# A change to a kernel

A Trainium2 kernel in raw Bass. Each change is traced through the code before it is run; then its result is given, and at the end why.

## The inputs

The reference program's inputs, by name, type and shape:

~~~text
x: float32 [4, 1024, 256]
ctx_1024: float32 [4, 77, 256]
mask_Bx1xSxS2_if1: int32 [4, 1, 1024, 77]
L0_attn_Wq: float32 [256, 256]
L0_attn_Wk: float32 [256, 256]
L0_attn_Wv: float32 [256, 256]
L0_attn_Wf1: float32 [256, 16]
L0_attn_Wf2: float32 [16, 256]
L0_attn_Wg: float32 [256, 16]
L0_attn_Wo1: float32 [256, 16]
L0_attn_Wo2: float32 [16, 256]
L0_attn_ln_w: float32 [256]
L0_attn_Wout: float32 [256, 256]
L0_xattn_Wq: float32 [256, 256]
L0_xattn_Wk: float32 [256, 256]
L0_xattn_Wv: float32 [256, 256]
L0_xattn_Wo: float32 [256, 256]
L0_xattn_bo: float32 [256]
L0_ffn_centroids: float32 [8, 256]
L0_ffn_routing_bias: float32 [8]
L0_ffn_Wfc_r: float32 [8, 1024, 256]
L0_ffn_Wproj_r: float32 [8, 256, 1024]
L0_ffn_Wfc_sh: float32 [2, 1024, 256]
L0_ffn_Wproj_sh: float32 [2, 256, 1024]
~~~

## The kernel

This version passes the check below. Parts that the changes do not touch are left out, as marked.

~~~python
from contextlib import ExitStack
import concourse.bass as bass
from concourse import mybir
F32 = mybir.dt.float32
I32 = mybir.dt.int32
ALU = mybir.AluOpType
ACT = mybir.ActivationFunctionType
AX = mybir.AxisListType
B, N, D = 4, 1024, 256
H, HD = 16, 16
SK = 77
NSH, NR, F = 2, 8, 1024
NE = NSH + NR
P = 128
KC = D // P
FG = F // P
W = B * P
TILES = N // P
QH = 4
HV, HC = 8, 4
CH = 2
NV = 2 * CH
NCH = 32
SB = CH * NCH
NSB = N // SB
R = P // SB
Q = P // NCH
# ... lines 28 to 33 stand in the diff
MAX_PASSES = W // P
LN_EPS = 1e-5
# ... lines 36 to 41 left out
MOVES = 2 * B
# ... lines 43 to 47 left out
EXPERTS = range(NE)
LATE = NE - 5
STEP = 8
ROUTE = 25
def decoder_layer(nc, x, xT, ctxT, mask, wkv, wqr, wf1, wf2, wg, wo1, wo2, ln_w, wout,
                  cqT, ckT, cvT, coT, cbo, centT, rbias, wfcT, wpT, out):
    with ExitStack() as ctx:
        def sb(name, shape, dt=F32):
            return ctx.enter_context(nc.sbuf_tensor(name, shape, dt))
        def sem(name):
            return ctx.enter_context(nc.semaphore(name))
        ident, twice = sb("ident", [P, P]), sb("twice", [P, P])
        before, ones = sb("before", [P, P]), sb("ones", [P, P])
# ... lines 61 to 66 left out
        w_kv = sb("w_kv", [P, KC, 2 * D])
        w_q = sb("w_q", [P, KC, D])
        w_f1 = sb("w_f1", [P, KC, HD])
        low_rank = sb("low_rank", [4 * HD + 1, D])
        w_f2, w_o2, c_bo = low_rank[0:HD], low_rank[2 * HD:3 * HD], low_rank[4 * HD:4 * HD + 1]
        w_g = sb("w_g", [P, KC, H])
        w_o1 = sb("w_o1", [P, KC, HD])
        w_out = sb("w_out", [P, KC, D])
        lnw = sb("lnw", [P, KC])
# ... lines 76 to 82 stand in the diff
        x1 = sb("x1", [P, B, D])
        xtf = sb("xtf", [P, KC, W])
        qT = sb("qT", [P, KC, W])
        imask = sb("imask", [P, B, SK], I32)
        cap = sb("cap", [P, B, SK])
        probs = sb("probs", [P, B, H, SK])
        least = sb("least", [P, B, H])
# ... lines 90 to 96 stand in the diff
        gate = sb("gate", [P, B, D])
        x2 = x1
        xo1T = qT[2 * HD:3 * HD, 0]
        o_rows = sb("o_rows", [P, B, D])
# ... lines 101 to 103 left out
        chosen = sb("chosen", [P, B + 1, NR])
# ... lines 105 to 110 left out
        first_row = sb("first_row", [P, NR])
        row_of = sb("row_of", [P, 2, B])
        rows = sb("rows", [P, 2, 2, B], I32)
# ... lines 114 to 120 stand in the diff
        hT = sb("hT", [P, FG // 2, W])
        hR = hT[:, 0:2].rearrange("p a (g n) -> p (a g) n", n=P)
        xg_rows = sb("xg_rows", [P, D])
        xg = sb("xg", [P, KC, P])
        y = sb("y", [P, D])
        y_back = sb("y_back", [P, 2, B, D])
# ... lines 127 to 134 stand in the diff
        beta = sb("beta", [P, CH, H])
        zp = sb("zp", [P, CH, D])
# ... lines 137 to 140 left out
        coef = sb("coef", [P, CH, H, NV])
# ... lines 142 to 150 left out
        osum = sb("osum", [P, NCH, CH, HV])
        otm = sb("otm", [P, CH, H, 2, HV])
        ps = ctx.enter_context(nc.psum_tensor("ps", [P, 8, 512], F32))
        in_rows = [nc.dram_tensor(f"in_rows{i}", (REGION * P, D), F32, kind="Internal").ap() for i in range(2)]
        out_rows = [nc.dram_tensor(f"out_rows{i}", (REGION * P, D), F32, kind="Internal").ap() for i in range(2)]
# ... lines 156 to 168 stand in the diff
         gelu_done, y_ps, y_sb, y_stored, y_complete, gathered, combined, rows_zeroed) = map(sem, """
            attn_w_in xattn_w_in ctx_in xt_in expert_in0 expert_in1 tile_in mask_in o_stored out_stored
# ... lines 171 to 177 stand in the diff
            y_complete gathered combined rows_zeroed""".split())
        expert_in, expert_used = (expert_in0, expert_in1), (expert_used0, expert_used1)
        ln_stats, ln_seen, ln_mv, ln_rstd, ln_out = ([sem(f"{what}{kind}") for kind in range(4)] for what in
                                                     ("stats", "stats_seen", "mv", "rstd", "norm"))
        LN_GATE, LN_1, LN_2, LN_3 = range(4)
# ... lines 183 to 189 left out
        def row(v):
            return v.rearrange("(a n) -> a n", a=1)
        def later(sb_at):
            return not isinstance(sb_at, int) or sb_at > 0
# ... lines 194 to 203 left out
        def _(sp):
# ... lines 205 to 223 left out
            def store_tile(m):
                sp.wait_ge(ln_out[LN_3], m * B + B)
                sp.dma_start(one(out, m).rearrange("m g b d -> g (m b) d"), y_out[:, :, :]).then_inc(out_stored, 16)
# ... lines 227 to 234 left out
            def period(p, m=None, f=None, load=None, bound=False, stored=None, ahead=R, stores=(None,) * R):
                def xt(j):
# ... lines 237 to 253 left out
                used(f, LATE + 3)
                used(f, LATE + 4)
# ... lines 256 to 269 stand in the diff
                if not bound:
                    used(m, 4)
                elif m < TILES - 1:
                    used(m, 8)
                    used(m, 9)
            sp.sem_inc(o_stored, 1)
            sp.sem_inc(out_stored, 1)
            load_xt(0)
            for dst, src in ((w_f1, wf1), (w_g, wg), (w_kv, wkv), (w_q, wqr)):
                sp.dma_start(dst[:, :, :], chunked(src)).then_inc(attn_w_in, 16)
            sp.dma_start(w_f2, wf2).then_inc(attn_w_in, 16)
            for b in range(B):
                sp.dma_start(hT[:, 0:KC, b * SK:(b + 1) * SK], chunked(ctxT[b])).then_inc(ctx_in, 16)
            sp.dma_start(hT[:, 2].rearrange("p (c n) -> p c n", c=KC), chunked(ckT)).then_inc(ctx_in, 16)
            sp.dma_start(hT[:, 3].rearrange("p (c n) -> p c n", c=KC), chunked(cvT)).then_inc(ctx_in, 16)
            load_xt(1)
            load_tile(0)
            for dst, src in ((c_q[:, :, :], cqT), (c_o[:, :, :], coT), (cent[:, :, 0], centT), (cent[:, :, 1], centT), (w_o1[:, :, :], wo1), (w_out[:, :, :], wout)):
# ... lines 288 to 294 stand in the diff
            sp.wait_ge(pool_const, 1)
            for dst in (*in_rows, *out_rows):
                sp.dma_start(dst.rearrange("(p r) d -> p r d", p=P), o_rows[:, 0:1].to_broadcast([P, REGION, D])
# ... lines 298 to 305 left out
            period(8, 7, bound=True, stored=6, ahead=0)
            store_tile(7)
            sp.wait_ge(out_stored, 16 * TILES + 1)
# ... lines 309 to 333 stand in the diff
                        i = nc.tensor.transpose(ps[:, A0 + c, b * P:(b + 1) * P], src[:, b, c * P:(c + 1) * P], ident[:, :])
# ... lines 335 to 347 left out
            def project_rows(n):
                pe.wait_ge(ln_out[LN_GATE], n * B + B)
# ... lines 350 to 356 left out
            def queries(m):
                pe.wait_ge(ln_out[LN_1], m * B + B)
# ... lines 359 to 366 left out
            def scores(m):
                for b in range(B):
                    for two in range(2):
                        if b:
                            pe.wait_ge(sc_sb, m * (2 * B) + (2 * b + two - 1))
                        for half in range(2):
                            for j in range(2):
                                rows = slice(QK * HD * (2 * two + j), QK * HD * (2 * two + j + 1))
                                i = mm(ps[:, (UP, A0)[two] + j, half * QK * SK:(half + 1) * QK * SK],
                                       qT[rows, half, b * P:(b + 1) * P], keys[rows, half, b].rearrange("p h k -> p (h k)"),
# ... lines 377 to 383 stand in the diff
                        pe.wait_ge(eT_sb, m * (4 * B) + (nth - len(TURNED) + 1))
                    for h in range(QH):
                        i = nc.tensor.transpose(ps[0:SK, TURNED[nth % len(TURNED)], h * P:(h + 1) * P], probs[:, b, q * QH + h], ident[:, :])
                    i.then_inc(eT_ps, 1)
            def weigh_values(m, b):
                pe.wait_ge(eT_sb, m * (4 * B) + (4 * b + 4))
                for h in range(H):
                    rows = slice(h % 8 // 2 * 2 * HD, (h % 8 // 2 + 1) * 2 * HD)
                    i = mm(ps[rows, WEIGHED[h // 8], b * P:(b + 1) * P], vals[:, b, h], eT[0:SK, h], start=h % 2 == 0, stop=h % 2 == 1,
# ... lines 393 to 398 stand in the diff
                    o = ps[:, A0 + b // 2, (b % 2) * D:(b % 2 + 1) * D]
                    mm(o, ones[4 * HD:4 * HD + 1, :], c_bo, start=True, stop=False)
                    for c in range(KC):
                        i = mm(o, xtf[:, c, b * P:(b + 1) * P], c_o[:, c], start=False, stop=c == KC - 1)
                i.then_inc(wo_ps, 1)
            def router(m):
# ... lines 405 to 415 stand in the diff
                mm(count_ps, before[:, :], chosen[:, :, :].rearrange("g b e -> g (b e)"), start=True, stop=False)
                for b in range(B):
# ... lines 418 to 423 stand in the diff
                if e == 0:
                    pe.wait_ge(x2T_sb, m * 2 + 2)
                def up(g):
                    pe.wait_ge(sh_gelu, m * (2 * FG) + (e * FG + g + 1))
                    for c in range(KC):
                        ins = mm(ps[:, UP + g % 2, :], fc[:, par, c, g * P:(g + 1) * P], x2T[:, c],
                                 start=c == 0, stop=c == KC - 1)
                    ins.then_inc(sh_ps, 1)
                def down(g):
# ... lines 433 to 451 stand in the diff
                edges = [pe.value_load(bounds[0:1, e - NSH:e - NSH + 1], min_val=0, max_val=TILES * MAX_ALL)
# ... lines 453 to 461 left out
            def routed(m, e, lo, hi):
                par = e % 2
                pe.wait_ge(expert_in[par], m * (16 * NE) + 32 * (e // 2 + 1))
# ... lines 465 to 481 left out
                pe.wait_ge(y_ps, hi + 1)
                pe.sem_inc(expert_used[par], 1)
# ... lines 484 to 494 stand in the diff
                    if f is not None and e > LATE:
                        drained(f, bounds_of[e][0])
                    part()
                    if f is not None:
# ... lines 499 to 509 stand in the diff
                def start():
# ... lines 511 to 518 stand in the diff
                def attend():
                    if m is not None:
                        banks_read(1)
# ... lines 522 to 524 left out
                def weigh():
# ... lines 526 to 528 left out
                    if m is not None:
# ... lines 530 to 544 stand in the diff
                    if bound and preps == Q:
# ... lines 546 to 552 stand in the diff
                    banks_read(3)
                    gate_rows(upcoming - FIRST_BOUND)
                if m is not None:
                    own = EXPERTS[NSH:] if bound else EXPERTS[NSH:LATE]
                    bounds_of = load_bounds(m, own)
                    first_rows(m, bounds_of[NSH][0])
# ... lines 559 to 581 stand in the diff
                           hT[:, 3, c * D:(c + 1) * D], start=c == 0, stop=c == KC - 1)
                i.then_inc(ctx_v_ps, 1)
            pe.wait_ge(xattn_w_in, 10 * 16)
# ... lines 585 to 593 left out
            period(8, 7, bound=True, preps=0)
# ... lines 595 to 614 stand in the diff
                    fn(dst[:, c], ps[:, A0 + c, :], ACT.Copy, scale=scale).then_inc(done, 1)
            def gate_rows(n):
                out_of_banks(xtf, gx_ps, gx_sb, n)
                act.wait_ge(xo1_ps, n + 1)
                fn(xo1T, ps[2 * HD:3 * HD, A0, :], ACT.Copy).then_inc(xo1_sb, 1)
                act.wait_ge(gate_ps, n + 1)
                fn(halves(gate[:, :, :]), ps[:, A0:A0 + 2, :], ACT.Sigmoid).then_inc(gate_sb, 1)
# ... lines 622 to 635 left out
            def exponentials(m, b):
                act.wait_ge(min_done, m * B + (b + 1))
                for h in range(H):
                    i = fn(probs[:, b, h], probs[:, b, h], ACT.Exp, bias=least[:, b, h:h + 1], scale=-1.0,
                           accum_out=weight_sum[:, b, h:h + 1])
                i.then_inc(exp_done, 1)
            def turn_weights(m, b):
                for q in range(H // QH):
                    nth = b * (H // QH) + q
# ... lines 645 to 663 stand in the diff
                fn(w_tok[:, m % 2, 1], rone[:, 4], ACT.Sigmoid, scale=-1.0).then_inc(w_done, 1)
            def shared(m, e, between=lambda: None):
                for g in range(FG):
                    act.wait_ge(sh_ps, m * (2 * FG) + (e * FG + g + 1))
                    fn(hT[:, g % 4], ps[:, UP + g % 2, :], ACT.Gelu).then_inc(sh_gelu, 1)
                    if g == 3:
                        between()
            def load_bounds(m, experts):
                act.wait_ge(bounds_done, m + 1)
                act.sem_inc(bounds_seen_act, 1)
# ... lines 674 to 678 left out
            def rows_turned(m, n):
                act.wait_ge(turn_ps, n)
                fn(xg[:, :, :].rearrange("p c n -> p (c n)"), ps[:, UP, 0:KC * P], ACT.Copy).then_inc(xg_sb, 1)
# ... lines 682 to 686 left out
            def routed_experts(m, experts, before=()):
                base, bounds_of = load_bounds(m, experts)
                if experts[0] == NSH:
                    first_rows(m, base)
                for i, e in enumerate(experts):
                    if i < len(before):
                        before[i]()
                    routed(m, e, base, *bounds_of[e])
                return bounds_of[experts[-1]][1]
            def routed(m, e, base, lo, hi):
                fn(tiny[:, :], tiny[:, :], ACT.Gelu).then_inc(warm, 1)
                with act.If(lo < hi), act.Fori(lo, hi) as n:
# ... lines 699 to 707 left out
                    act.wait_ge(y_stored, n * 16 + 1)
# ... lines 709 to 776 stand in the diff
                fn(w_out[:, c], w_out[:, c], ACT.Copy, scale=lnw[:, c:c + 1]).then_inc(wout_scaled, 1)
# ... lines 778 to 786 left out
        def _(pool):
# ... lines 788 to 793 left out
            def scatter(m, i):
                k, b = divmod(i, B)
# ... lines 796 to 804 stand in the diff
                    pool.wait_ge(y_complete, m + 1)
                    if m:
                        pool.wait_ge(combined, m * MOVES)
# ... lines 808 to 812 left out
            def preparations(sb_at):
# ... lines 814 to 820 left out
                def k_square():
                    pool.wait_ge(kv_sb, sb_at * CH + CH)
# ... lines 823 to 864 left out
            def prepare(sb_at, i, op):
                if i:
                    pool.wait_ge(prep_pool, prep_before(sb_at) + i)
                op().then_inc(prep_pool, 1)
            def steps(sb_at, keep, following=True, jobs=()):
                ops = list(enumerate(preparations(sb_at + 1))) if following else []
                first = PREP_FROM_SECOND if sb_at % R else PREP_FROM_KEPT if keep else PREP_FROM
                def output_terms(c):
                    pool.wait_ge(copied, (sb_at - KEEP) * NCH + (c + 1))
                    tt(oprod[:, c % 2], SE_out[:, c % 2].unsqueeze(1).to_broadcast([P, CH, HV, EH]),
                       rec_q[:, c].unsqueeze(2).to_broadcast([P, CH, HV, EH]), ALU.mult).then_inc(o_terms, 1)
# ... lines 876 to 887 left out
            def const(ins):
                nonlocal consts
                consts += 1
                ins.then_inc(pool_set, 1)
            def ordered():
                pool.wait_ge(pool_set, consts)
# ... lines 894 to 900 stand in the diff
                                     allow_small_or_imprecise_dtypes=True))
# ... lines 902 to 952 left out
        def _(dve):
            tt = nc.vector.tensor_tensor
            red = nc.vector.tensor_reduce
            def due(t, first, count, at_once=1):
                return [i for i in range(count) if first + i // at_once == t]
# ... lines 958 to 976 left out
            def caps(t, m):
                if t == 0:
                    dve.wait_ge(mask_in, m * 16 + 16)
                    nc.vector.tensor_scalar(cap[:, :, :], imask[:, :, :], 0.0, -HUGE, ALU.not_equal, ALU.mult).then_inc(cap_half, 1)
# ... lines 981 to 983 left out
            def bound_rows(t, n, at):
                for a in due(t, at["gated"], 2, 2):
                    dve.wait_ge(gate_sb, n + 1)
                    dve.wait_ge(o_stored, n * (R * CH * B * 16) + ((FIRST_BOUND * R + R - KEEP) * CH * B * 16 + 1))
                    tt(halves(att)[:, a], halves(o_rows[:, :, :])[:, a], halves(gate[:, :, :])[:, a], ALU.mult).then_inc(gated, 1)
                layer_norm(t, at[LN_GATE], LN_GATE, n, att, att, (gated, n * 2 + 2))
                add_banks(t, at["x_plus"], xin[:, :, :], (wout_ps, n + 1), x_plus)
            def minima(t, m, at):
                for i in due(t, at, 2 * B, 2):
                    b = i // 2
                    if i % 2 == 0:
                        dve.wait_ge(cap_done, m + 1)
                        dve.wait_ge(sc_sb, m * (2 * B) + (2 * b + 2))
                        tt(probs[:, b], probs[:, b], cap[:, b].unsqueeze(1).to_broadcast([P, H, SK]), ALU.max).then_inc(capped, 1)
# ... lines 998 to 1011 stand in the diff
                index = index8[:, :].unsqueeze(1).to_broadcast([P, B, NR])
# ... lines 1013 to 1015 left out
                def then(ins):
                    nonlocal n
                    n += 1
                    ins.then_inc(route, 1)
                def after():
                    dve.wait_ge(route, m * ROUTE + n)
# ... lines 1022 to 1076 left out
                    after()
                    copy(rows[:, m % 2], row_of[:, :, :]).then_inc(rows_done, 1)
# ... lines 1079 to 1084 stand in the diff
                    layer_norm(t, at[LN_1], LN_1, m, xin[:, :, :], x1[:, :, :], (x_plus, n * 2 + 2))
# ... lines 1086 to 1093 stand in the diff
                    if t == at["routing"] + lag:
                        routing(m, part)
            def combine(t, m, at):
                if t == at:
                    dve.wait_ge(acc_sb, m * 2 + 3)
                    dve.wait_ge(w_done, m * 2 + 2)
                    dve.wait_ge(gathered, (m + 1) * (MOVES * 16))
                    for k in range(2):
                        for b in range(B):
                            if k:
                                dve.wait_ge(combined, m * MOVES + b + 1)
                            nc.vector.scalar_tensor_tensor(y_out[:, b], y_back[:, k, b], w_tok[:, m % 2, k, b:b + 1], y_out[:, b],
                                                           ALU.mult, ALU.add).then_inc(combined, 1)
# ... lines 1107 to 1180 left out
            def last_outputs(sb_at):
# ... lines 1182 to 1185 left out
                for i in range(CH):
                    ins = nc.vector.transpose(otm[:, i].rearrange("p h a v -> p v (h a)"), osum[:, :, i].rearrange("p n v -> p v n"))
# ... lines 1188 to 1235 left out
            for t in range(2):
                combine(t, 7, 0)
# ... lines 1238 to 1245 stand in the diff
           L0_ffn_Wproj_sh):
# ... lines 1247 to 1269 left out
~~~

## The check

Each version is built for the chip and then run in the instruction-level simulator with its race detector on. The run must end, and the outputs must be finite and agree with the reference within bounds. A version can fail by a data race, a semaphore race, a deadlock, NaN or inf, wrong values, a read of memory that it has not written, or a refusal by the build. The simulator fills memory that was never written with NaN and refuses most reads of bytes that still belong to an earlier tile. The race detector takes semaphore waits and drains, with what follows from them, as order. Queue order serves between TensorE's matmuls and transposes, except in the row-tile case below; on another engine it does not order a compute instruction's write after an earlier compute instruction's read, whatever the distance. It also counts as data races, when nothing orders them, two engines on one PSUM bank and 32-partition quadrant, reads included; two matmuls from different row tiles of one tiling mode into one bank and quadrant; and two Pool instructions in which different Q7 cores both read or both write the same 16 partitions, the cores being counted from each operand's start partition. A wait on an engine's compute instruction covers its earlier compute instructions. Most reads of SBUF or PSUM bytes last written under another tensor's name are refused, padding included.

## Change 1, to the kernel above

~~~diff
--- before.py
+++ after.py
@@ -28,6 +28,7 @@
 O_FIRST = (3 * N - N) // 3
 KEEP = O_FIRST // SB
 FIRST_BOUND = O_FIRST // P
+SKIPPED = (O_FIRST - KEEP * SB) // CH
 RING = 2
 EH = HD + NV
 QK = 2
@@ -76,7 +77,7 @@
         c_q = sb("c_q", [P, KC, D])
         c_o = sb("c_o", [P, KC, D])
         cent = sb("cent", [P, KC, 2, NR])
-        r_bias = sb("r_bias", [1, 2, NR])
+        r_bias = sb("r_bias", [1, B, 2, NR])
         keys = sb("keys", [P, KC, B, QK, SK])
         vals = sb("vals", [SK, B, H, 2 * HD])
         xin = sb("xin", [P, B, D])
@@ -90,7 +91,7 @@
         eT = sb("eT", [P, H, P])
         att = eT[:, 0:B * D // P].rearrange("g h d -> g (h d)").rearrange("g (b d) -> g b d", b=B)
         weight_sum = sb("weight_sum", [P, B, H])
-        rden = sb("rden", [P, H])
+        rden = sb("rden", [P, B, H, HD])
         stats = sb("stats", [P, B, 6])
         mv = sb("mv", [P, B, 2])
         rstd = sb("rstd", [P, B])
@@ -114,7 +115,6 @@
         pass_base = sb("pass_base", [1, 1])
         edges = sb("edges", [1, NR + 1])
         bounds = sb("bounds", [1, NR + 1], I32)
-        x2f = sb("x2f", [P, B, D])
         x2T = xtf
         fc = sb("fc", [P, 2, KC, F])
         pj = sb("pj", [P, 2, FG, D])
@@ -127,8 +127,8 @@
         y_out = sb("y_out", [P, B, D])
         tiny = sb("tiny", [1, 1])
         xtp = sb("xtp", [P, KC, B, SB])
-        xf1T = sb("xf1T", [HD, P])
-        graw = sb("graw", [P, H])
+        xf1T = sb("xf1T", [HD, CH, P])
+        graw = sb("graw", [P, CH, H])
         vec = sb("vec", [P, CH, 5, D])
         fbuf = sb("fbuf", [P, CH, D])
         qbuf = sb("qbuf", [P, CH, D])
@@ -156,13 +156,16 @@
         ACC, UP, STATE, A0, A1, PRE = 0, 2, 4, 5, 6, 7
         TURNED = UP, UP + 1, A0
         WEIGHED = A1, PRE
+        KV = A0, A1
+        LOW = {False: (PRE, ACC), True: (PRE, UP + 1)}
+        QUERY = {False: ACC + 1, True: UP}
         SE = ps[:, STATE, 0:RING * HV * EH].rearrange("p (r v e) -> p r v e", r=RING, v=HV)
         count_ps = ps[:, PRE, P + H + H:P + H + H + (B + 1) * NR]
         (attn_w_in, xattn_w_in, ctx_in, xt_in, expert_in0, expert_in1, tile_in, mask_in, o_stored, out_stored,
          pool_set, pool_const, dve_const, ctx_k_ps, ctx_v_ps, ctx_done, prep_a_ps, prep_b_ps, xf1_sb, fq_sb,
          kv_sb, sum_seen, prep_pool, block_laid, v_placed, step_done, decayed, copied, o_terms, o_sums, o_ready,
          cap_half, cap_done, x1T_ps, x1T_sb, q_ps, q_sb, sc_ps, sc_sb, capped, min_done, exp_done, eT_ps,
-         eT_sb, rden_done, shares_done, attT_ps, attT_sb, wo_ps, resid, x2T_ps, x2f_sb, x2T_sb, rt_ps, rt_sb,
+         eT_sb, rden_done, attT_ps, spread_ps, spread_sb, attT_sb, wo_ps, resid, x2T_ps, doubled, x2T_sb, rt_ps, rt_sb,
          route, w_done, picked, pos_ps, bounds_done, bounds_seen_pe, bounds_seen_act, gx_ps, gx_sb, xo1_ps,
          xo1_sb, gate_ps, gate_sb, gated, wout_scaled, gT_ps, gT_sb, wout_ps, x_plus, sh_ps, sh_gelu,
          expert_used0, expert_used1, acc_ps, acc_sb, warm, rows_done, scattered, xg_in, turn_ps, xg_sb, up_ps,
@@ -171,7 +174,7 @@
             pool_set pool_const dve_const ctx_k_ps ctx_v_ps ctx_done prep_a_ps prep_b_ps xf1_sb fq_sb kv_sb
             sum_seen prep_pool block_laid v_placed step_done decayed copied o_terms o_sums o_ready cap_half
             cap_done x1T_ps x1T_sb q_ps q_sb sc_ps sc_sb capped min_done exp_done eT_ps eT_sb rden_done
-            shares_done attT_ps attT_sb wo_ps resid x2T_ps x2f_sb x2T_sb rt_ps rt_sb route w_done picked
+            attT_ps spread_ps spread_sb attT_sb wo_ps resid x2T_ps doubled x2T_sb rt_ps rt_sb route w_done picked
             pos_ps bounds_done bounds_seen_pe bounds_seen_act gx_ps gx_sb xo1_ps xo1_sb gate_ps gate_sb
             gated wout_scaled gT_ps gT_sb wout_ps x_plus sh_ps sh_gelu expert_used0 expert_used1 acc_ps
             acc_sb warm rows_done scattered xg_in turn_ps xg_sb up_ps gelu_done y_ps y_sb y_stored
@@ -256,14 +259,14 @@
                 used(m, 0)
                 if bound:
                     xt(1)
+                if f is not None:
+                    store_tile(f)
+                if stored is not None:
+                    store_tile(stored)
                 used(m, 1)
                 used(m, 2)
-                if f is not None:
-                    store_tile(f)
                 used(m, 3)
                 if bound:
-                    if stored is not None:
-                        store_tile(stored)
                     for e in EXPERTS[4:8]:
                         used(m, e)
                 outputs(1)
@@ -288,7 +291,7 @@
                 sp.dma_start(dst, chunked(src)).then_inc(xattn_w_in, 16)
             sp.dma_start(w_o2, wo2).then_inc(xattn_w_in, 16)
             sp.dma_start(c_bo, row(cbo)).then_inc(xattn_w_in, 16)
-            sp.dma_start(r_bias[:, 1], row(rbias)).then_inc(xattn_w_in, 16)
+            sp.dma_start(r_bias[:, :, 1], row(rbias).unsqueeze(1).to_broadcast([1, B, NR])).then_inc(xattn_w_in, 16)
             sp.dma_start(lnw[:, :], ln_w.rearrange("(c p) -> p c", p=P), allow_slow_non_contiguous=True).then_inc(xattn_w_in, 16)
             load_expert(0)
             load_expert(1)
@@ -309,25 +312,28 @@
         @block.tensor
         def _(pe):
             mm = nc.tensor.matmul
-            def prepare(sb_at, i):
-                at = sb_at * CH + i
-                xt = [xtp[:, c].rearrange("p b (n i) -> p i b n", i=CH)[:, i] for c in range(KC)]
-                if i == 0:
-                    pe.wait_ge(xt_in, sb_at * (16 * KC) + 16 * KC)
+            def prepare(sb_at, acc_busy=False):
+                at = sb_at * CH
+                low, query = LOW[acc_busy], QUERY[acc_busy]
+                xt = [[xtp[:, c].rearrange("p b (n i) -> p i b n", i=CH)[:, i] for c in range(KC)] for i in range(CH)]
+                pe.wait_ge(xt_in, sb_at * (16 * KC) + 16 * KC)
                 if later(at):
                     pe.wait_ge(kv_sb, at)
-                for c in range(KC):
-                    mm(ps[0:HD, PRE, 0:P], w_f1[:, c], xt[c], start=c == 0, stop=c == KC - 1)
-                for c in range(KC):
-                    ins = mm(ps[:, PRE, P:P + H], xt[c], w_g[:, c], start=c == 0, stop=c == KC - 1)
-                ins.then_inc(prep_a_ps, 1)
-                for c in range(KC):
-                    mm(ps[:, A0, :], xt[c], w_kv[:, c], start=c == 0, stop=c == KC - 1)
-                if isinstance(sb_at, int) and sb_at >= KEEP:
+                for i in range(CH):
                     for c in range(KC):
-                        mm(ps[:, A1, 0:D], xt[c], w_q[:, c], start=c == 0, stop=c == KC - 1)
-                pe.wait_ge(xf1_sb, at * 2 + 2)
-                mm(ps[:, PRE, D:2 * D], xf1T[:, :], w_f2, start=True, stop=True).then_inc(prep_b_ps, 1)
+                        mm(ps[0:HD, low[i], 0:P], w_f1[:, c], xt[i][c], start=c == 0, stop=c == KC - 1)
+                    for c in range(KC):
+                        ins = mm(ps[:, low[i], P:P + H], xt[i][c], w_g[:, c], start=c == 0, stop=c == KC - 1)
+                    ins.then_inc(prep_a_ps, 1)
+                for i in range(CH):
+                    for c in range(KC):
+                        mm(ps[:, KV[i], :], xt[i][c], w_kv[:, c], start=c == 0, stop=c == KC - 1)
+                    if isinstance(sb_at, int) and sb_at >= KEEP:
+                        for c in range(KC):
+                            mm(ps[:, query, i * D:(i + 1) * D], xt[i][c], w_q[:, c], start=c == 0, stop=c == KC - 1)
+                for i in range(CH):
+                    pe.wait_ge(xf1_sb, (at + i) * 2 + 2)
+                    mm(ps[:, low[i], D:2 * D], xf1T[:, i], w_f2, start=True, stop=True).then_inc(prep_b_ps, 1)
             def turn(src, done):
                 for c in range(KC):
                     for b in range(B):
@@ -377,7 +383,7 @@
                                        start=True, stop=True, tile_position=(rows.start, 0))
                         i.then_inc(sc_ps, 1)
             def turn_weights(m, b):
-                pe.wait_ge(shares_done, m * B + (b + 1))
+                pe.wait_ge(exp_done, m * B + (b + 1))
                 for q in range(H // QH):
                     nth = b * (H // QH) + q
                     if nth >= len(TURNED):
@@ -393,6 +399,14 @@
                            tile_position=(0, rows.start))
                     if b == B - 1 and h % 8 == 7:
                         i.then_inc(attT_ps, 1)
+            def spread_sums(m):
+                pe.wait_ge(rden_done, m + 1)
+                pe.wait_ge(acc_sb, m * 2 + 1)
+                for c in range(KC):
+                    for b in range(B):
+                        i = nc.tensor.transpose(ps[:, ACC + c, b * P:(b + 1) * P],
+                                                rden[:, b, c * 8:(c + 1) * 8].rearrange("p h d -> p (h d)"), ident[:, :])
+                    i.then_inc(spread_ps, 1)
             def project(m):
                 pe.wait_ge(attT_sb, m * 2 + 2)
                 for b in range(B):
@@ -405,11 +419,12 @@
                 pe.wait_ge(ln_out[LN_2], m * B + B)
                 turn(x2, x2T_ps)
                 pe.wait_ge(x2T_sb, m * 2 + 2)
+                mm(ps[:, A0, 0:B * 2 * NR], ones[0:1, :], r_bias[:, :, :, :].rearrange("a b n e -> a (b n e)"), start=True, stop=False)
                 for b in range(B):
                     o = ps[:, A0, b * 2 * NR:(b + 1) * 2 * NR]
                     for c in range(KC):
-                        mm(o, x2T[:, c, b * P:(b + 1) * P], cent[:, c].rearrange("p n e -> p (n e)"), start=c == 0, stop=False)
-                    i = mm(o, ones[0:1, :], r_bias[:, :, :].rearrange("a n e -> a (n e)"), start=False, stop=True)
+                        i = mm(o, x2T[:, c, b * P:(b + 1) * P], cent[:, c].rearrange("p n e -> p (n e)"), start=False,
+                               stop=b == B - 1 and c == KC - 1)
                 i.then_inc(rt_ps, 1)
             def places(m):
                 pe.wait_ge(picked, m + 1)
@@ -418,6 +433,11 @@
                     i = mm(count_ps[:, (b + 1) * NR:(B + 1) * NR], ones[:, :],
                            chosen[:, b].unsqueeze(1).to_broadcast([P, B - b, NR]), start=False, stop=b == B - 1)
                 i.then_inc(pos_ps, 1)
+            def residual(m):
+                pe.wait_ge(acc_sb, m * 2 + 1)
+                for b in range(B):
+                    i = mm(ps[:, ACC + b // 2, (b % 2) * D:(b % 2 + 1) * D], twice[:, :], x2[:, b], start=b % 2 == 0, stop=False)
+                i.then_inc(doubled, 1)
             def shared(m, e, between=lambda: None):
                 par = e % 2
                 pe.wait_ge(expert_in[par], m * (16 * NE) + 32 * (e // 2 + 1))
@@ -433,19 +453,22 @@
                     pe.wait_ge(sh_gelu, m * (2 * FG) + (e * FG + g + 3))
                     for b in range(B):
                         ins = mm(ps[:, ACC + b // 2, (b % 2) * D:(b % 2 + 1) * D], hT[:, g % 4, b * P:(b + 1) * P], pj[:, par, g],
-                                 start=e == 0 and g == 0 and b % 2 == 0, stop=False)
+                                 start=False, stop=e == NSH - 1 and g == FG - 1 and b % 2 == 1)
                     return ins
                 for g in range(4):
                     up(g)
                 between()
                 if e == 0:
-                    pe.wait_ge(acc_sb, m * 2 + 1)
+                    residual(m)
                 for g in range(4):
                     down(g)
                     up(g + 4)
                 for g in range(4, FG):
                     ins = down(g)
                 ins.then_inc(expert_used[par], 1)
+                if e == NSH - 1:
+                    pe.wait_ge(expert_used[par], m * (NE // 2) + 1)
+                    pe.sem_inc(acc_ps, 1)
             def load_bounds(m, experts):
                 pe.wait_ge(bounds_done, m + 1)
                 pe.sem_inc(bounds_seen_pe, 1)
@@ -484,11 +507,6 @@
             def drained(m, hi):
                 pe.wait_ge(xg_sb, hi + (m + 1))
                 pe.wait_ge(y_sb, hi + 1)
-            def residual(m):
-                pe.wait_ge(x2f_sb, m + 1)
-                for b in range(B):
-                    i = mm(ps[:, ACC + b // 2, (b % 2) * D:(b % 2 + 1) * D], twice[:, :], x2f[:, b], start=False, stop=b % 2 == 1)
-                i.then_inc(acc_ps, 1)
             def last_experts(f, between):
                 bounds_of = load_bounds(f, EXPERTS[LATE:]) if f is not None else {}
                 for e, part in zip(EXPERTS[LATE:], between):
@@ -499,11 +517,10 @@
                         routed(f, e, *bounds_of[e])
                 if f is not None:
                     drained(f, bounds_of[NE - 1][1])
-                    residual(f)
             def period(p, m=None, f=None, bound=False, preps=Q, upcoming=None, begun=False, begin=False):
                 def prep(q):
                     if q < preps:
-                        prepare(p * R + (q // CH + 1), q % CH)
+                        prepare(p * R + (q // CH + 1), bound and q > 0)
                 def banks_read(q):
                     done = p * Q + (min(q, preps - 1) + CH + 1)
                     pe.wait_ge(kv_sb, min(done, NSB * CH) if isinstance(p, int) else done)
@@ -511,8 +528,11 @@
                     if bound:
                         pe.wait_ge(gate_sb, m - FIRST_BOUND + 1)
                     if not begun:
+                        if f is not None:
+                            pe.wait_ge(acc_sb, f * 2 + 3)
+                        elif bound:
+                            pe.wait_ge(acc_sb, m * 2 + 1)
                         prep(0)
-                        prep(1)
                     if bound:
                         banks_read(1)
                         project_rows(m - FIRST_BOUND)
@@ -530,15 +550,18 @@
                         for b in range(B):
                             turn_weights(m, b)
                             weigh_values(m, b)
-                        pe.wait_ge(attT_sb, m * 2 + 2)
-                    if not bound:
-                        prep(2)
-                        prep(3)
+                        spread_sums(m)
                 def finish():
                     if m is not None:
-                        banks_read(1 if bound else 3)
+                        banks_read(1)
                         project(m)
-                last_experts(f, (start, attend, weigh, finish, lambda: None))
+                def second():
+                    if not bound:
+                        if m is not None:
+                            pe.wait_ge(resid, m * 2 + 2)
+                        prep(2)
+                        banks_read(3)
+                last_experts(f, (start, attend, weigh, finish, second))
                 if m is not None:
                     router(m)
                     shared(m, 0, lambda: places(m))
@@ -546,7 +569,6 @@
                         pe.wait_ge(rt_sb, m + 1)
                         pe.wait_ge(route, m * ROUTE + ROUTE_PARTS[6])
                         prep(2)
-                        prep(3)
                         banks_read(3)
                     shared(m, 1)
                 if upcoming is not None and not bound:
@@ -559,23 +581,22 @@
                     for e in own:
                         if begin and e == own[-1]:
                             pe.wait_ge(route, m * ROUTE + ROUTE)
-                            for i in range(CH):
-                                prepare((p + 1) * R + 1, i)
+                            pe.wait_ge(acc_sb, m * 2 + 3)
+                            prepare((p + 1) * R + 1)
                         routed(m, e, *bounds_of[e])
                 if bound:
                     drained(m, bounds_of[NE - 1][1])
-                    residual(m)
             pe.sem_inc(y_ps, 1)
             pe.wait_ge(pool_const, 1)
             pe.wait_ge(attn_w_in, 5 * 16)
-            for i in range(CH):
-                prepare(0, i)
+            prepare(0)
             pe.wait_ge(ctx_in, 6 * 16)
             for half in range(KC):
                 for c in range(KC):
                     i = mm(ps[:, UP + half, 0:B * SK], hT[:, 2, c * D + half * P:c * D + (half + 1) * P], hT[:, c, 0:B * SK],
                            start=c == 0, stop=c == KC - 1)
                 i.then_inc(ctx_k_ps, 1)
+            pe.wait_ge(kv_sb, CH)
             for b in range(B):
                 for c in range(KC):
                     i = mm(ps[0:SK, ACC + b // 2, (b % 2) * D:(b % 2 + 1) * D], hT[:, c, b * SK:(b + 1) * SK],
@@ -595,20 +616,24 @@
         @block.scalar
         def _(act):
             fn = nc.scalar.activation
-            def prepare(sb_at, i):
-                at = sb_at * CH + i
-                act.wait_ge(prep_a_ps, at + 1)
-                fn(xf1T[:, :], ps[0:HD, PRE, 0:P], ACT.Copy).then_inc(xf1_sb, 1)
-                fn(graw[:, :], ps[:, PRE, P:P + H], ACT.Copy).then_inc(xf1_sb, 1)
-                act.wait_ge(xf1_sb, at * 2 + 2)
-                if i == 0 and later(sb_at):
+            def prepare(sb_at, acc_busy=False):
+                at = sb_at * CH
+                low, query = LOW[acc_busy], QUERY[acc_busy]
+                for i in range(CH):
+                    act.wait_ge(prep_a_ps, at + i + 1)
+                    fn(xf1T[:, i], ps[0:HD, low[i], 0:P], ACT.Copy).then_inc(xf1_sb, 1)
+                    fn(graw[:, i], ps[:, low[i], P:P + H], ACT.Copy).then_inc(xf1_sb, 1)
+                act.wait_ge(xf1_sb, at * 2 + 2 * CH)
+                if later(sb_at):
                     act.wait_ge(block_laid, laid_before(sb_at))
-                fn(beta[:, i], graw[:, :], ACT.Sigmoid).then_inc(fq_sb, 1)
-                act.wait_ge(prep_b_ps, at + 1)
-                fn(fbuf[:, i], ps[:, PRE, D:2 * D], ACT.Sigmoid).then_inc(fq_sb, 1)
+                fn(beta[:, :, :], graw[:, :, :], ACT.Sigmoid).then_inc(fq_sb, 1)
+                for i in range(CH):
+                    act.wait_ge(prep_b_ps, at + i + 1)
+                    fn(fbuf[:, i], ps[:, low[i], D:2 * D], ACT.Sigmoid).then_inc(fq_sb, 1)
                 if isinstance(sb_at, int) and sb_at >= KEEP:
-                    fn(qbuf[:, i], ps[:, A1, 0:D], ACT.Silu).then_inc(fq_sb, 1)
-                fn(vec[:, i, K_COL:V_COL + 1].rearrange("p c d -> p (c d)"), ps[:, A0, :], ACT.Silu).then_inc(kv_sb, 1)
+                    fn(qbuf[:, :, :].rearrange("p i d -> p (i d)"), ps[:, query, 0:CH * D], ACT.Silu).then_inc(fq_sb, 1)
+                for i in range(CH):
+                    fn(vec[:, i, K_COL:V_COL + 1].rearrange("p c d -> p (c d)"), ps[:, KV[i], :], ACT.Silu).then_inc(kv_sb, 1)
             def out_of_banks(dst, ready, done, m, scale=1.0):
                 for c in range(KC):
                     act.wait_ge(ready, m * 2 + (c + 1))
@@ -645,19 +670,14 @@
                     act.wait_ge(eT_ps, m * (4 * B) + (nth + 1))
                     fn(eT[0:SK, q * QH:(q + 1) * QH].rearrange("k h g -> k (h g)"), ps[0:SK, TURNED[nth % len(TURNED)], :], ACT.Copy
                        ).then_inc(eT_sb, 1)
-            def weighed(m):
+            def spread_sums(m):
                 for c in range(KC):
-                    act.wait_ge(attT_ps, m * 2 + (c + 1))
-                    fn(xtf[:, c], ps[:, WEIGHED[c], :], ACT.Copy).then_inc(attT_sb, 1)
+                    act.wait_ge(spread_ps, m * 2 + (c + 1))
+                    fn(xtf[:, c], ps[:, ACC + c, :], ACT.Copy).then_inc(spread_sb, 1)
             def router(m):
                 out_of_banks(x2T, x2T_ps, x2T_sb, m)
                 act.wait_ge(rt_ps, m + 1)
                 fn(rt[:, :, :].rearrange("g b e -> g (b e)"), ps[:, A0, 0:B * 2 * NR], ACT.Sigmoid).then_inc(rt_sb, 1)
-                act.wait_ge(ln_out[LN_2], m * B + B)
-                if m:
-                    act.wait_ge(scattered, m * (MOVES * 16))
-                fn(x2f[:, :, :].rearrange("g b d -> g (b d)"), x2[:, :, :].rearrange("g b d -> g (b d)"), ACT.Copy
-                   ).then_inc(x2f_sb, 1)
             def weights(m):
                 act.wait_ge(route, m * ROUTE + 14)
                 fn(w_tok[:, m % 2, 0], rone[:, 4], ACT.Sigmoid).then_inc(w_done, 1)
@@ -709,68 +729,70 @@
                     fn(y[:, :], ps[:, UP + 1, 0:D], ACT.Copy).then_inc(y_sb, 1)
                     act.wait_ge(y_sb, n + 2)
                     act.dma_start(out_rows[m % 2][bass.ds(at * P, P)], y[:, :]).then_inc(y_stored, 16)
-            def sums(m, hi):
+            def sums(m):
                 act.wait_ge(acc_ps, m + 1)
                 act.wait_ge(out_stored, m * 16 + 1)
                 for a in range(2):
                     fn(halves(y_out[:, :, :])[:, a], ps[:, ACC + a, :], ACT.Copy).then_inc(acc_sb, 1)
+            def all_stored(hi):
                 act.wait_ge(y_stored, hi * 16 + 1)
                 act.sem_inc(y_complete, 1)
             def last_experts(f, between):
                 if f is not None:
-                    sums(f, routed_experts(f, EXPERTS[LATE:], between))
+                    all_stored(routed_experts(f, EXPERTS[LATE:], between))
                 else:
                     for part in between:
                         part()
             def period(p, m=None, f=None, bound=False, preps=Q, upcoming=None, begun=False, begin=False):
                 def prep(q):
                     if q < preps:
-                        prepare(p * R + (q // CH + 1), q % CH)
+                        prepare(p * R + (q // CH + 1), bound and q > 0)
                 def start():
                     if not begun:
                         prep(0)
-                        prep(1)
                     if bound:
                         project_rows(m - FIRST_BOUND)
                 def attend():
                     if m is not None:
                         queries(m)
                         scores(m)
+                        if not bound:
+                            exponentials(m, 0)
                 def weigh():
                     if bound and upcoming is not None:
                         gate_rows(upcoming - FIRST_BOUND)
                     if m is not None:
-                        exponentials(m, 0)
+                        if bound:
+                            exponentials(m, 0)
                         for b in range(B):
                             if b + 1 < B:
                                 exponentials(m, b + 1)
                             turn_weights(m, b)
-                        weighed(m)
+                        spread_sums(m)
+                def second():
                     if not bound:
                         prep(2)
-                        prep(3)
-                last_experts(f, (start, attend, weigh, lambda: None, lambda: None))
+                last_experts(f, (start, attend, weigh, lambda: None, second))
                 if m is not None:
                     router(m)
                     shared(m, 0, lambda: weights(m))
                     if bound:
                         prep(2)
-                        prep(3)
                     shared(m, 1)
+                    sums(m)
                 if upcoming is not None and not bound:
                     gate_rows(upcoming - FIRST_BOUND)
                 if m is not None:
                     own = EXPERTS[NSH:] if bound else EXPERTS[NSH:LATE]
-                    ahead = [lambda: None] * (len(own) - 1) + [lambda: [prepare((p + 1) * R + 1, i) for i in range(CH)]]
+                    ahead = [lambda: None] * (len(own) - 1) + [lambda: prepare((p + 1) * R + 1)]
                     hi = routed_experts(m, own, ahead if begin else ())
                 if bound:
-                    sums(m, hi)
+                    all_stored(hi)
             act.sem_inc(sh_gelu, 2)
             act.sem_inc(acc_sb, 1)
             act.sem_inc(y_sb, 1)
             act.sem_inc(y_stored, 1)
-            for i in range(CH):
-                prepare(0, i)
+            prepare(0)
             act.wait_ge(pool_const, 1)
             act.wait_ge(xattn_w_in, 10 * 16)
             for c in range(KC):
@@ -796,9 +818,8 @@
                 if i == 0:
                     pool.wait_ge(rows_zeroed, 4 * 16)
                     pool.wait_ge(rows_done, m + 1)
-                    pool.wait_ge(x2f_sb, m + 1)
                 nc.gpsimd.indirect_dma_start(in_rows[m % 2], bass.IndirectOffsetOnAxis(ap=rows[:, m % 2, k, b:b + 1], axis=0),
-                                             x2f[:, b], None).then_inc(scattered, 16)
+                                             x2[:, b], None).then_inc(scattered, 16)
             def gather(m, i):
                 k, b = divmod(i, B)
                 if i == 0:
@@ -894,7 +915,7 @@
             memset, select = nc.gpsimd.memset, nc.gpsimd.affine_select
             for dst, value in ((ident[:, :], 0.0), (twice[:, :], 0.0), (before[:, :], 1.0), (ones[:, :], 1.0), (head_mask[:, :], 1.0),
                                (lower[:, :, :], 1.0), (neg_half[:, :], -0.5), (neg_one[:, :], -1.0), (ln_eps[:, :], LN_EPS),
-                               (o_rows[:, :, :], 0.0), (r_bias[:, 0], 0.0), (chosen[:, B], 0.0), (tiny[:, :], 0.0), (osum[:, :, :, :], 0.0), (coef[:, :, :, :], 0.0)):
+                               (o_rows[:, :, :], 0.0), (r_bias[:, :, 0], 0.0), (chosen[:, B], 0.0), (tiny[:, :], 0.0), (osum[:, :, :, :], 0.0), (coef[:, :, :, :], 0.0)):
                 const(memset(dst, value))
             for dst, step, n, base in ((index8[:, :], 1, NR, -NR), (pass_at[:, :], P, MAX_PASSES, 0)):
                 const(nc.gpsimd.iota(dst, pattern=[[step, n]], base=base, channel_multiplier=0,
@@ -998,14 +1019,15 @@
                     else:
                         dve.wait_ge(capped, m * B + (b + 1))
                         red(least[:, b], probs[:, b], AX.X, ALU.min).then_inc(min_done, 1)
-            def shares(t, m, b, at):
+            def divisors(t, m, at):
                 if t == at:
-                    dve.wait_ge(exp_done, m * B + (b + 1))
-                    if b:
-                        dve.wait_ge(shares_done, m * B + b)
-                    nc.vector.reciprocal(rden[:, :], weight_sum[:, b]).then_inc(rden_done, 1)
-                    dve.wait_ge(rden_done, m * B + (b + 1))
-                    tt(probs[:, b], probs[:, b], rden[:, :].unsqueeze(2).to_broadcast([P, H, SK]), ALU.mult).then_inc(shares_done, 1)
+                    dve.wait_ge(exp_done, m * B + B)
+                    nc.vector.reciprocal(rden[:, :, :, :], weight_sum[:, :, :].unsqueeze(3).to_broadcast([P, B, H, HD])).then_inc(rden_done, 1)
+            def divided(t, m, at):
+                for c in due(t, at, KC, KC):
+                    dve.wait_ge(attT_ps, m * 2 + (c + 1))
+                    dve.wait_ge(spread_sb, m * 2 + (c + 1))
+                    tt(xtf[:, c], ps[:, WEIGHED[c], :], xtf[:, c], ALU.mult).then_inc(attT_sb, 1)
             def routing(m, part):
                 raw_s, biased = rt[:, :, 0:NR], rt[:, :, NR:2 * NR]
                 wide = lambda i: rone[:, i].unsqueeze(2).to_broadcast([P, B, NR])
@@ -1079,6 +1101,9 @@
                 assert n == ROUTE_PARTS[part + 1]
             def attention_after(t, m, bound, at):
                 caps(t, m)
+                if m and t == at[LN_1] + 1:
+                    dve.wait_ge(scattered, m * (MOVES * 16))
+                    dve.wait_ge(doubled, m)
                 if bound:
                     n = m - FIRST_BOUND
                     bound_rows(t, n, at)
@@ -1086,8 +1111,8 @@
                 else:
                     layer_norm(t, at[LN_1], LN_1, m, xin[:, :, :], x1[:, :, :], (tile_in, m * 16 + 16))
                 minima(t, m, at["minima"])
-                for b in range(B):
-                    shares(t, m, b, at["shares"][b])
+                divisors(t, m, at["divisors"])
+                divided(t, m, at["divided"])
                 add_banks(t, at["resid"], x1[:, :, :], (wo_ps, m + 1), resid)
                 layer_norm(t, at[LN_2], LN_2, m, x1[:, :, :], x2[:, :, :], (resid, m * 2 + 2))
                 for part, lag in enumerate(ROUTE_LAGS):
@@ -1238,8 +1263,8 @@
                 last_norm(t, 7, 0)
 ROUTE_PARTS = 0, 1, 5, 7, 11, 14, 22, ROUTE
 ROUTE_LAGS = 0, 0, 1, 1, 2, 10, 11
-FREE_AT = {1: 1, "minima": 33, "shares": (42, 44, 46, 49), "resid": 73, 2: 73, "routing": 84, "gather": 86, "scatter": 97, "combine": 106, 3: 107}
-BOUND_AT = {"gated": 3, 0: 3, "x_plus": 9, 1: 9, "minima": 17, "shares": (24, 26, 28, 31), "resid": 41, 2: 41, "routing": 52, "gather": 14, "scatter": 65, "combine": 34, 3: 35}
+FREE_AT = {1: 1, "minima": 24, "divisors": 44, "divided": 48, "resid": 62, 2: 62, "routing": 82, "gather": 84, "scatter": 95, "combine": 104, 3: 105}
+BOUND_AT = {"gated": 3, 0: 3, "x_plus": 9, 1: 9, "minima": 17, "divisors": 31, "divided": 33, "resid": 38, 2: 38, "routing": 49, "gather": 14, "scatter": 62, "combine": 34, 3: 35}
 def kernel(x, ctx_1024, mask_Bx1xSxS2_if1, L0_attn_Wq, L0_attn_Wk, L0_attn_Wv, L0_attn_Wf1, L0_attn_Wf2, L0_attn_Wg,
            L0_attn_Wo1, L0_attn_Wo2, L0_attn_ln_w, L0_attn_Wout, L0_xattn_Wq, L0_xattn_Wk, L0_xattn_Wv, L0_xattn_Wo,
            L0_xattn_bo, L0_ffn_centroids, L0_ffn_routing_bias, L0_ffn_Wfc_r, L0_ffn_Wproj_r, L0_ffn_Wfc_sh,
~~~

### Trace

1. Hunks in order.
- `SKIPPED` = (682-640)//2 = 21; no printed use.
- `r_bias` becomes [1,B,2,NR], `rden` [P,B,H,HD]; `x2f` is dropped; `xf1T` and `graw` gain a CH dimension.
- `KV`, `LOW`, `QUERY` name banks. Semaphores `shares_done`, `x2f_sb` go; `spread_ps`, `spread_sb`, `doubled` come.
- SP stores tiles before `used(m, 1)`; the r_bias DMA broadcasts.
- PE: `prepare` does both chunks at once, `turn_weights` waits on `exp_done`, `spread_sums` is new, router bias goes first, `residual` opens ACC, `acc_ps` comes after the shared experts, second prep moves.
- ACT: `prepare` is merged, `spread_sums` replaces `weighed`, the x2f copy goes, `sums` moves and `all_stored` splits off.
- Pool scatters from `x2`. DVE: `divisors` and `divided` replace `shares`; waits guard x1; new schedule tables.

2. Space. x2f frees 4096 bytes; rden adds 4032, xf1T 512, graw 64, r_bias 192. Net growth is 704 bytes per partition; the total cannot be formed.

3. Merged `prepare`, free form: low = PRE, ACC; KV = A0, A1; query = ACC+1. For sb 2, at = 4. PE waits kv_sb 4 (sb 1 done). ACT issues four xf1_sb increments (8 to 12) and waits for at*2+4 = 12. PE waits 10, then 12, before the w_f2 matmuls. Each reuse of low[i] follows ACT's two reads of that bank. The second query group starts with `start=True` in the same bank; as the Trainium skill's PSUM page says, this clears bits and not data, and group 0 is already complete. ACT reads query after `prep_b_ps`, which covers the earlier query matmuls. Operands [P,CH,H] for beta and 512 columns for qbuf match.

4. fq_sb now rises by 3 or 4 per superblock, formerly 4 or 6. Does anything wait on it? No printed line does; the printed Pool wait is `pool.wait_ge(kv_sb, sb_at * CH + CH)`, and kv is still last on ACT, so it covers beta, fbuf and qbuf. The remaining preparation lines are left out.

5. ACC as scratch at start. In period p with f, PE waits acc_sb f*2+3, meaning sums(f) has read ACC. Bound without f: m*2+1, the same tile. `begin` waits m*2+3. At prologue, `pe.wait_ge(kv_sb, CH)` protects ACC before the ctx values. Period 0 then writes ACC again through prep(0); the readout of the ctx values must precede it. Any wait on ctx_done lies in lines 585 to 593, left out. This stays an open place, neither a finding nor closed.

6. Bound prep(2): low = PRE, UP+1; query = UP. The last `down(7)` of shared 0 waits sh_gelu m*16+10; with the initial 2 this means all 8 Gelus have read UP and UP+1. A0 is covered by `rt_sb`, A1 by x2T_sb, and PRE by the route wait. Afterwards `banks_read(3)` waits 4p+6, equal to kv_sb after sb 2p+2. That frees UP before `up(0)` of expert 1.

7. Free second prep. It writes A0, A1, PRE, ACC and, for superblocks from `KEEP` on, ACC+1. A0/A1 held project output: `pe.wait_ge(resid, m * 2 + 2)`. PRE held weighed values: project waited attT_sb m*2+2. ACC and ACC+1 held spread sums: DVE waits spread_sb before attT_sb, so the ACT reads are ordered too. Nothing is left uncovered in this group.

8. Spread sums. PE transposes `rden[:, b, c*8:(c+1)*8]`, row (h%8)*16+d, column b*P+g. The weighed output has rows in 32-blocks of head pairs, with vals 2*HD wide, giving the same row. ACT writes xtf after q_ps, hence after queries read it. DVE multiplies PSUM by SBUF, which is one PSUM input and legal. rden of m+1 is written after DVE's own wait on spread_sb for m, which follows PE's reads. weight_sum of m+1 is written after ACT waited spread_ps, which follows rden_done. Bank ACC in spread is past `banks_read(1)` and acc_sb m*2+1. The division commutes with the weighted sum, so values agree.

9. Does the earlier exponentials(m, 0) block anything? ACT waits min_done, given at DVE t=24; that needs sc_sb from scores, already issued. `divisors` at 44 needs exp_done 4m+4, which depends on PE and ACT only. `divided` at 48 needs rden_done from 44. No circle forms.

10. Residual first. b=0 starts bank ACC, b=1 finds cleared bits and overwrites; b=2, 3 do the same in ACC+1. `down` adds everywhere with `start=False`. ACC's previous readers are covered: free by banks_read(3), bound by banks_read(1) and the spread chain. The acc_ps increment follows a wait on expert_used[1] >= 5m+1: for m=0 it is 1, for m=4 21, for m=7 36. Five odd experts per tile give exactly this at e=1 if the count starts at 0, and no initial increment is printed. So the sem_inc follows completion, rather than mere dispatch.

11. Router: the bias matmul is [1,128] by [1,64], start over all 64 columns; the following eight accumulate. Bias for index 0 is zeroed by Pool, index 1 is loaded by DMA; both halves are written for all b.

12. x2 lifetime. Scatter waits rows_done, after LN_2 on DVE. PE reads x2 for the turn and for `doubled`. The next x1 write needs scattered m*128 and doubled m, waited at at[LN_1]+1 and before the layer_norm call of that step. The stage at which layer_norm writes its output is left out; statistics, mean and rstd stages come before it, so it would lie at or after that step. In bound periods the wait is at t=10 with LN_1 at 9, the same relation.

13. Moved sums, the deadlock question. Tile m=3, free: ACT waits out_stored 49, the store of tile 2. That needs LN_3 of tile 2 after combine at t=104, which needs acc_sb 7 (given in the previous period), w_done 6 and gathered. Gather needs y_complete 3, from all_stored(2), before router(3). DVE's routing(3) from t=82 needs rt_sb and pos_ps, both before sums. Steps after 64 need prep(0); the next period's need prep(2), also earlier. SP: used(3,0) depends on shared 0, then the store, with no dependence on sums. Had used(m,2) stayed ahead, it would have closed a cycle; the move opens it.

14. Bound, m=6: stored=5, combine at 34, LN_3 at 35, all before shared(6). SP passes xt(1) after prep work at most, which ACT has before sums. Tile 0 has out_stored 1 from the initial increment. y_out is overwritten only after its store. The final combine(7) waits acc_sb 17 = 1+16.

15. Weighing. No printed line yields a certain fault. Open places are the ctx readout before period 0 reuses ACC, unseen waits on fq_sb, and the unseen layer_norm stage. The riskiest new access is ACC as scratch in the free second prep, closed by the attT_sb wait in project together with DVE's wait on spread_sb. The forecast is a pass, with a data race in the prologue as the main alternative.

Verdict before the run: it passes the check (chance of passing: 75 in 100).

### Result

The version passed the check.

## Why change 1 passed

A near version failed with a data race:

~~~text
PsumBankConflict: PSUM bank conflict (core 0): Activation READ(ps) and the earlier PE WRITE(ps) both use PSUM bank 3, partitions 0-31, and nothing orders them: the earlier instruction is PE instruction #18 and engine Activation is only synchronized with PE instructions through #14.
Prior Instruction I-492 :  PE Matmult out=[dt.float32@ps_set+1536:[[4096, 128], [1, 308]]] in=[dt.float32@hT_set+512:[[2048, 128], [1, 308]], dt.float32@hT_set+1408:[[2048, 128], [1, 128]]] start_tensor_calc=False stop_tensor_calc=True tile_size=(128, 128) tile_position=(0, 0)  update:S[ctx_k_ps]++1
[cut]
~~~

From that version to this one (the hunks that bear on the fault; 6 others are left out):

~~~diff
--- before.py
+++ after.py
@@ -157,5 +157,7 @@
         TURNED = UP, UP + 1, A0
         WEIGHED = A1, PRE
-        LOW, KV = (PRE, UP + 1), (A0, A1)
+        KV = A0, A1
+        LOW = {False: (PRE, ACC), True: (PRE, UP + 1)}
+        QUERY = {False: ACC + 1, True: UP}
         SE = ps[:, STATE, 0:RING * HV * EH].rearrange("p (r v e) -> p r v e", r=RING, v=HV)
         count_ps = ps[:, PRE, P + H + H:P + H + H + (B + 1) * NR]
@@ -311,6 +313,7 @@
         def _(pe):
             mm = nc.tensor.matmul
-            def prepare(sb_at):
+            def prepare(sb_at, acc_busy=False):
                 at = sb_at * CH
+                low, query = LOW[acc_busy], QUERY[acc_busy]
                 xt = [[xtp[:, c].rearrange("p b (n i) -> p i b n", i=CH)[:, i] for c in range(KC)] for i in range(CH)]
                 pe.wait_ge(xt_in, sb_at * (16 * KC) + 16 * KC)
@@ -319,7 +322,7 @@
                 for i in range(CH):
                     for c in range(KC):
-                        mm(ps[0:HD, LOW[i], 0:P], w_f1[:, c], xt[i][c], start=c == 0, stop=c == KC - 1)
+                        mm(ps[0:HD, low[i], 0:P], w_f1[:, c], xt[i][c], start=c == 0, stop=c == KC - 1)
                     for c in range(KC):
-                        ins = mm(ps[:, LOW[i], P:P + H], xt[i][c], w_g[:, c], start=c == 0, stop=c == KC - 1)
+                        ins = mm(ps[:, low[i], P:P + H], xt[i][c], w_g[:, c], start=c == 0, stop=c == KC - 1)
                     ins.then_inc(prep_a_ps, 1)
                 for i in range(CH):
@@ -328,8 +331,8 @@
                     if isinstance(sb_at, int) and sb_at >= KEEP:
                         for c in range(KC):
-                            mm(ps[:, UP, i * D:(i + 1) * D], xt[i][c], w_q[:, c], start=c == 0, stop=c == KC - 1)
+                            mm(ps[:, query, i * D:(i + 1) * D], xt[i][c], w_q[:, c], start=c == 0, stop=c == KC - 1)
                 for i in range(CH):
                     pe.wait_ge(xf1_sb, (at + i) * 2 + 2)
-                    mm(ps[:, LOW[i], D:2 * D], xf1T[:, i], w_f2, start=True, stop=True).then_inc(prep_b_ps, 1)
+                    mm(ps[:, low[i], D:2 * D], xf1T[:, i], w_f2, start=True, stop=True).then_inc(prep_b_ps, 1)
             def turn(src, done):
                 for c in range(KC):
@@ -590,4 +597,5 @@
                            start=c == 0, stop=c == KC - 1)
                 i.then_inc(ctx_k_ps, 1)
+            pe.wait_ge(kv_sb, CH)
             for b in range(B):
                 for c in range(KC):
@@ -609,10 +617,11 @@
         def _(act):
             fn = nc.scalar.activation
-            def prepare(sb_at):
+            def prepare(sb_at, acc_busy=False):
                 at = sb_at * CH
+                low, query = LOW[acc_busy], QUERY[acc_busy]
                 for i in range(CH):
                     act.wait_ge(prep_a_ps, at + i + 1)
-                    fn(xf1T[:, i], ps[0:HD, LOW[i], 0:P], ACT.Copy).then_inc(xf1_sb, 1)
-                    fn(graw[:, i], ps[:, LOW[i], P:P + H], ACT.Copy).then_inc(xf1_sb, 1)
+                    fn(xf1T[:, i], ps[0:HD, low[i], 0:P], ACT.Copy).then_inc(xf1_sb, 1)
+                    fn(graw[:, i], ps[:, low[i], P:P + H], ACT.Copy).then_inc(xf1_sb, 1)
                 act.wait_ge(xf1_sb, at * 2 + 2 * CH)
                 if later(sb_at):
@@ -621,7 +630,7 @@
                 for i in range(CH):
                     act.wait_ge(prep_b_ps, at + i + 1)
-                    fn(fbuf[:, i], ps[:, LOW[i], D:2 * D], ACT.Sigmoid).then_inc(fq_sb, 1)
+                    fn(fbuf[:, i], ps[:, low[i], D:2 * D], ACT.Sigmoid).then_inc(fq_sb, 1)
                 if isinstance(sb_at, int) and sb_at >= KEEP:
-                    fn(qbuf[:, :, :].rearrange("p i d -> p (i d)"), ps[:, UP, 0:CH * D], ACT.Silu).then_inc(fq_sb, 1)
+                    fn(qbuf[:, :, :].rearrange("p i d -> p (i d)"), ps[:, query, 0:CH * D], ACT.Silu).then_inc(fq_sb, 1)
                 for i in range(CH):
                     fn(vec[:, i, K_COL:V_COL + 1].rearrange("p c d -> p (c d)"), ps[:, KV[i], :], ACT.Silu).then_inc(kv_sb, 1)
~~~

The easiest place to break is the prologue, where `prepare(0)` is followed by the context matmuls.

In the near version `LOW` was `(PRE, UP + 1)` for every call. `prepare(0)` puts 8 low-rank and gate matmuls, 4 key-value matmuls and 2 `w_f2` matmuls on PE. The context-key loop adds 4 more, with no wait on ACT in between. Counted from 1, #14 is the second `w_f2` matmul and #18 is the context-key matmul with `half` 1, `c` 1. The message agrees: output offset 1536 is bank 3 (`UP + 1`), width 308 is `B * SK`, and it updates `ctx_k_ps`. ACT is synchronised through #14, so its read is likely `fbuf[:, 1]` from `ps[:, LOW[i], D:2 * D]`.

Now `LOW[False]` is `(PRE, ACC)`, so no read by ACT in `prepare(0)` touches `UP` or `UP + 1`. The context-value matmuls do write `ACC`. `pe.wait_ge(kv_sb, CH)` holds them until both of ACT's last `vec` activations, and so its earlier read of `ACC`, are complete.

The deciding rule is in the check and the message: two engines on one bank and 32-partition quadrant need order. The Trainium skill's PSUM page makes this a real `PSUM_COLLISION` if the two accesses overlap in time; the near version on a chip is not run.

The trace in hindsight. Step 5 decided most: it closed the new use of `ACC` in the prologue with `pe.wait_ge(kv_sb, CH)`. It never asked about `UP + 1` under the context-key matmuls, where the near version failed, so the real risk was closed only in part.

Step 9 is false in "exp_done 4m+4, which depends on PE and ACT only". `exponentials` waits on `min_done`, which DVE increments, for all four b, at t = 24 to 27 in the free table. These precede 44, so its conclusion stands.

Steps 4, 5 and 12 rested on left-out lines: other waits on `fq_sb`, the readout of the context values, and the stage where `layer_norm` writes. The pass settles these for the simulator only. Step 13's "steps after 64 need prep(0)" also rests on unseen lines.

To carry over. When scratch use moves to another PSUM bank, check in the prologue too that the next matmuls into the old and the new bank wait for the other engine's last read there.
